# A change to a kernel

A Trainium2 kernel in raw Bass. Each change is traced through the code before it is run; then its result is given, and at the end why.

## The inputs

From the reference program:

~~~python
kernel_name = 'mk_conv_attn_hybrid_d4_conv_nhwc384_r4_16881e'
~~~

The reference program's inputs, by name, type and shape:

~~~text
x: float32 [16, 16, 16, 96]
L0_conv_ln1_w: float32 [96]
L0_conv_ln1_b: float32 [96]
L0_conv_qkv_w: float32 [96, 288]
L0_conv_qkv_b: float32 [288]
L0_conv_proj_w: float32 [96, 96]
L0_conv_proj_b: float32 [96]
L0_conv_rpb_table: float32 [225, 12]
L0_conv_ln2_w: float32 [96]
L0_conv_ln2_b: float32 [96]
L0_conv_mlp_w1: float32 [96, 384]
L0_conv_mlp_b1: float32 [384]
L0_conv_mlp_w2: float32 [384, 96]
L0_conv_mlp_b2: float32 [96]
L1_conv_n1_g: float32 [96]
L1_conv_n1_b: float32 [96]
L1_conv_w_in: float32 [96, 192]
L1_conv_b_in: float32 [192]
L1_conv_k_conv: float32 [3, 3, 1, 192]
L1_conv_on_g: float32 [192]
L1_conv_on_b: float32 [192]
L1_conv_w_out: float32 [192, 96]
L1_conv_b_out: float32 [96]
L1_conv_n2_g: float32 [96]
L1_conv_n2_b: float32 [96]
L1_conv_w1: float32 [96, 384]
L1_conv_b1: float32 [384]
L1_conv_w2: float32 [384, 96]
L1_conv_b2: float32 [96]
L2_attn_Wqkv: float32 [96, 1152]
L2_attn_Wproj: float32 [384, 96]
L2_attn_bproj: float32 [96]
L2_ffn_W1: float32 [384, 96]
L2_ffn_b1: float32 [384]
L2_ffn_W2: float32 [96, 384]
L2_ffn_b2: float32 [96]
L3_attn_Wk: float32 [96, 96]
L3_attn_Wq: float32 [96, 96]
L3_attn_Wv: float32 [96, 96]
L3_attn_Wp: float32 [96, 96]
L3_attn_bp: float32 [96]
L3_ffn_gate_w: float32 [96, 4]
L3_ffn_gate_b: float32 [4]
L3_ffn_w1: float32 [4, 96, 384]
L3_ffn_b1: float32 [4, 384]
L3_ffn_w2: float32 [4, 384, 96]
L3_ffn_b2: float32 [4, 96]
~~~

## The kernel

This version passes the check below. Parts that the changes do not touch are left out, as marked.

~~~python
from contextlib import ExitStack
import numpy as np
import concourse.bass as bass
from concourse import mybir
F32 = mybir.dt.float32
BF16 = mybir.dt.bfloat16
ALU = mybir.AluOpType
ACT = mybir.ActivationFunctionType
AX = mybir.AxisListType
P = 128
IMAGES = 16
SIDE = 16
TOK = SIDE * SIDE
C = 96
TILES = IMAGES * TOK // P
HID = 4 * C
KH = HID // P
LN_EPS = 1e-5
WS = 8
WTOK = WS * WS
H0 = 12
D0 = C // H0
CI = 2 * C
# ... lines 24 to 27 left out
GRID = SIDE + 2
GROUPS = 5
GIMG = IMAGES // GROUPS
GT = 2 * GIMG
# ... lines 32 to 34 left out
def after(eng, sem, count):
    if not isinstance(count, int) or count > 0:
        eng.wait_ge(sem, count)
def alone(eng, k):
    eng.wait_ge(k.started, 1)
def pairs(eng, steps, body):
    for s in range(2):
        body(s, s, s == 0)
    with eng.Fori(1, steps // 2) as g:
        for s in range(2):
            body(g * 2 + s, s, False)
class Core:
# ... lines 47 to 50 left out
    def sb(self, name, shape, dt=F32, ctx=None):
        return (ctx or self.ctx).enter_context(self.nc.sbuf_tensor(name, shape, dt))
    def sems(self, prefix, names):
        self.sem[prefix] = {n: self.nc.alloc_semaphore(name=f"{prefix}_{n}") for n in names.split()}
        self.live += self.sem[prefix].values()
        return self.sem[prefix]
# ... lines 57 to 71 left out
def in_turn(steps, body):
    for n in range(steps):
        body(n, n % 2, n == 0, n == steps - 1)
# ... lines 75 to 79 left out
def halves(pe, out, weights, moving, **flags):
    for i in range(2):
        columns = slice(64 * i, 64 * i + 64)
        last = pe.matmul(out[columns], weights[:, columns], moving, **flags)
    return last
# ... lines 85 to 88 left out
def normalise(pool, k, s, n, count, y, bias, free, tiles=None):
# ... lines 90 to 95 left out
    mean = tiles_of(k.MV, tiles, count)[:, :, 0:1]
# ... lines 97 to 110 left out
def next_first_step(pool, k, s, steps):
    count, bias = k.next_norm
    pool.wait_ge(s["mv"], 4)
    normalise(pool, k, s, steps, count, k.Y[0][:, 0:count, :], bias, steps, 0)
def add_new(dve, k, s, n, count, new):
    x = tiles_of(k.X, n * count, count)
    dve.tensor_tensor(x, x, new, ALU.add).then_inc(s["x"], 1)
def statistics(dve, k, s, n, count, unrolled=True):
    alone(dve, k)
    dve.wait_ge(s["x"], n + 1)
    after(dve, s["mv"], n)
    for t in range(count):
        last = dve.bn_stats(k.stats[:, t, :], k.X[:, bass.ds(n * count + t, 1), :])
    last.then_inc(s["bn"], 1)
    alone(dve, k)
    dve.wait_ge(s["bn"], n + 1)
    if unrolled:
        for t in range(count):
            last = dve.bn_aggr(k.MV[:, n * count + t, :], k.stats[:, t, :])
        last.then_inc(s["mv"], 1)
        return
    for t in range(count):
        last = dve.bn_aggr(k.aggr[:, t, :], k.stats[:, t, :])
    last.then_inc(s["ag"], 1)
    dve.wait_ge(s["ag"], n + 1)
    dve.tensor_copy(tiles_of(k.MV, n * count, count), k.aggr[:, 0:count, :]).then_inc(s["mv"], 1)
def add_and_stats(dve, k, s, n, count, new):
    add_new(dve, k, s, n, count, new)
    statistics(dve, k, s, n, count)
LN_SEMS = "var centred rstd y xb x bn ag mv "
# ... lines 141 to 143 left out
def setup(k, bank, a):
    nc = k.nc
    s = k.sems("set", "x0 x1 x2 x3 w wr pad ones bv bvwp bp cst bias bn ag mv")
    sb = k.sb
    k.X = sb("X", [P, TILES, C])
    k.MV = sb("MV", [P, TILES, 2])
    k.ident = sb("ident", [P, P])
# ... lines 151 to 154 left out
    k.ones = sb("ones", [P, P])
# ... lines 156 to 160 left out
    k.hT = [sb(f"hT{i}", [C, 512]) for i in range(2)]
    loads, table_loads = [], []
    def weight(name, shape, src, dst=None):
# ... lines 164 to 184 left out
    for wx in range(2):
        for qy in range(WS):
            src = bass.AP(tensor=table.tensor, offset=qy * span * H0, ap=[[H0, WS], [span * H0, WS], [1, WS * H0]])
            p0 = wx * WTOK + qy * WS
            table_loads.append((bias0r[p0:p0 + WS].rearrange("q (y x) h -> q y (x h)", y=WS), src))
    def mlp(p, g, b, w1, b1, w2, b2):
        return dict(g=column(p + "g", g), b=column(p + "b", b), w1=weight(p + "w1", [C, HID], w1),
                    b1=weight(p + "b1", [P, KH], b1.rearrange("(k p) -> p k", p=P)),
                    w2=weight(p + "w2", [P, KH, C], w2.rearrange("(k p) c -> p k c", p=P)), b2=row(p + "b2", b2))
# ... lines 194 to 196 left out
    first, loads = loads, k.late
# ... lines 198 to 200 left out
    k.win = sb("w_in", [C, 2 * P])
# ... lines 202 to 204 left out
    k.kconv, k.wout = sb("k_conv", [P, 2, 9]), sb("w_out", [P, 2, C])
    k.stack2 = weight("stack2", [P, CI - P], a["stack2"])
    for j, p0, channels in ((0, 0, slice(0, P)), (1, 0, slice(P, CI)), (1, CI - P, slice(P, CI))):
        rows = slice(p0, p0 + channels.stop - channels.start)
# ... lines 209 to 213 left out
    k.mixer = weight("mixer", [P, 2, TOK], a["mixer"].rearrange("(j p) t -> p j t", p=P))
    k.mlp1 = mlp("m1", a["L1_conv_n2_g"], a["L1_conv_n2_b"], a["L1_conv_w1"], a["L1_conv_b1"],
                 a["L1_conv_w2"], a["L1_conv_b2"])
    wide = [C, PAIRS2, 2, 64]
    k.wq2, k.wk2 = sb("w_q2", wide), sb("w_k2", wide)
    for part, t in enumerate((k.wq2, k.wk2)):
# ... lines 220 to 226 left out
    k.bp2 = row("w_bp2", a["L2_attn_bproj"])
# ... lines 228 to 246 left out
    k.g76, k.g19 = HID // GROUPS, C // GROUPS
    k.less1, k.less2 = sb("f_less1", [k.g76, GROUPS, C]), sb("f_less2", [k.g19, GROUPS, HID])
    k.part = sb("f_part", [P, 2, GROUPS])
    k.mean = sb("f_mean", [P, 2, GROUPS])
    k.f1 = weight("f_w1", [k.g76, GROUPS, C], a["L2_ffn_W1"][0:GROUPS * k.g76, :].rearrange("(g o) c -> o g c", g=GROUPS))
    k.f2 = weight("f_w2", [k.g19, GROUPS, HID], a["L2_ffn_W2"][0:GROUPS * k.g19, :].rearrange("(g o) c -> o g c", g=GROUPS))
    def x_load(eng, image):
        src = a["x"].rearrange("b (y i) w d -> (i w) (b y) d", i=WS)
# ... lines 255 to 272 left out
        pool.tensor_copy(k.bias0[:].rearrange("p h k -> p k h"), bias0r[:, ::-1, :]).then_inc(s["bias"], 1)
# ... lines 274 to 282 left out
        for dst, src in first:
            act.dma_start(dst, src, allow_slow_non_contiguous=True).then_inc(s["w"], 16)
        for dst, src in table_loads:
# ... lines 286 to 301 left out
        last = dve.bn_stats(k.stats[:, 6 + t, :], k.X[:, 2 * i + t, None, :])
# ... lines 303 to 305 left out
        last = dve.bn_aggr(k.MV[:, 2 * i + t, :], k.stats[:, 6 + t, :])
    last.then_inc(s["mv"], 1)
def window_attention(k, bank, begin):
    nc = k.nc
    s = k.sems("wa", LN_SEMS + "late init pad bq T hT qk q kx vp v sc add mx sub exp pt pte av rec a oT oTe pj")
    with ExitStack() as ctx:
        def sb(name, shape, dt=F32):
            return k.sb("wa_" + name, shape, dt, ctx)
# ... lines 314 to 321 left out
        S = [sb(f"s{i}", [P, H0, WTOK]) for i in range(4)]
        mx = [sb(f"mx{i}", [P, H0, 1]) for i in range(4)]
        PT = [sb(f"pt{i}", [P, 2, 3, P]) for i in range(2)]
        rec = sb("rec", [P, H0 // 2, 2, 1])
        A = [sb(f"a{i}", [P, 2, C]) for i in range(2)]
        AT = sb("at", [C, TOK])
        scale = float(D0) ** -0.5
        with nc.Block() as block:
# ... lines 330 to 358 left out
            def _(pe):
# ... lines 360 to 378 left out
                def scores(u):
# ... lines 380 to 385 left out
                    for w in range(2):
                        o = (2 * t + w) * WTOK
                        for g in range(3):
                            rows = slice(32 * g, 32 * g + 32)
# ... lines 390 to 413 left out
                def outputs_t(n):
                    pe.wait_ge(s["a"], 2 * n + 2)
                    pe.wait_ge(s["hT"], min(n + 5, IMAGES))
                    for t in range(2):
                        rows = bank[0][0:C, t * P:(t + 1) * P].rearrange("p (i v c) -> p v i c", i=WS, v=2)
# ... lines 419 to 455 left out
            def _(act):
# ... lines 457 to 477 left out
                def values(n):
                    act.wait_ge(s["vp"], n + 1)
                    after(act, s["av"], 2 * n - 6)
                    for half in range(2):
                        rows = slice(half * WTOK, (half + 1) * WTOK)
                        src = bank[1][rows, 0:4 * C].rearrange("p (v j i d) -> p v j i d", v=4, i=2, d=D0)
# ... lines 484 to 505 left out
            def _(dve):
                def heads_out(u):
                    n, t = u // 2, u % 2
                    dve.wait_ge(s["av"], u + 1)
# ... lines 510 to 512 left out
                    dve.reciprocal(rec[:], o[:, :, 16:18, None]).then_inc(s["rec"], 1)
                    dve.wait_ge(s["rec"], u + 1)
                    dve.tensor_tensor(A[n % 2][:, t, :].rearrange("p (j i d) -> p j i d", j=H0 // 2, i=2),
                                      o[:, :, 0:16].rearrange("p j (i d) -> p j i d", i=2),
                                      rec[:].broadcast_to([P, H0 // 2, 2, D0]), ALU.mult).then_inc(s["a"], 1)
                def residual(n):
                    dve.wait_ge(s["pj"], n + 1)
                    dve.wait_ge(s["xb"], n + 1)
                    add_new(dve, k, s, n, 2, bank[0][:, 0:2 * C].rearrange("p (t c) -> p t c", t=2))
                def keys_by_head(n):
                    dve.wait_ge(s["qk"], n + 1)
                    after(dve, s["sc"], 2 * n - 2)
                    dve.scalar_tensor_tensor(out=kx[n % 2][:], in0=bank[1][0:C, None, TOK:2 * TOK].broadcast_to([C, G4, TOK]),
                                             scalar=k.bk0[:], in1=k.headmask[:, :, None].broadcast_to([C, G4, TOK]),
                                             op0=ALU.add, op1=ALU.mult).then_inc(s["kx"], 1)
                def maxima(u):
                    dve.wait_ge(s["add"], u + 1)
                    dve.tensor_reduce(mx[u % 4][:, :, 0], S[u % 4][:], AX.X, ALU.max).then_inc(s["mx"], 1)
                def biased_scores(u):
                    x = S[u % 4]
                    dve.wait_ge(s["sc"], u + 1)
                    if u == 0:
                        dve.wait_ge(k.sem["set"]["bias"], 1)
                    after(dve, s["pt"], 2 * u - 6)
                    dve.tensor_tensor(x[:].rearrange("p (g j) k -> p g (j k)", g=3), k.banks[:, 3:6, 0:G4 * WTOK],
                                      k.bias0[:].rearrange("p (g j) k -> p g (j k)", g=3), ALU.add).then_inc(s["add"], 1)
# ... lines 539 to 542 left out
                last.then_inc(s["init"], 1)
                dve.wait_ge(s["init"], 1)
# ... lines 545 to 551 left out
                for u in range(FIRST, LAST + 1):
                    n, odd = u // 2, u % 2 == 1
                    if not odd and 0 <= n - 3 < IMAGES:
                        residual(n - 3)
# ... lines 556 to 558 left out
                        keys_by_head(n + 1)
                    if 0 <= u < HALVES:
                        biased_scores(u)
                        maxima(u)
                    if odd and 0 <= n - 3 < IMAGES:
# ... lines 564 to 572 stand in the diff
        with nc.Block() as block:
            @block.gpsimd
            def _(pool):
                k.clear_retired()
                def body(n, slot, first):
                    normalise(pool, k, s, n, 4, k.Y[slot][:, 0:4, :], w["b2"], n - 1)
                pairs(pool, steps, body)
# ... lines 580 to 588 stand in the diff
                                          start=(j == 0), stop=(j == KH - 1))
                    last.then_inc(s["down"], 1)
                def body(n, slot, first):
                    pe.wait_ge(s["y"], n + 1)
                    after(pe, s["hT"], n)
                    for t in range(4):
                        last = pe.transpose(bank[6][0:C, t * P:(t + 1) * P], k.Y[slot][:, t, :], k.ident[:])
                    last.then_inc(s["T"], 1)
                    if not first:
                        down(n - 1, 1 - slot)
                    pe.wait_ge(s["hT"], n + 1)
# ... lines 600 to 606 stand in the diff
                def body(n, slot, first):
                    after(act, s["down"], n - 1)
                    for j in range(KH):
                        act.wait_ge(s["up"], KH * n + j + 1)
                        act.activation(G[slot][:, j, :], bank[3 * slot + j][:], ACT.Gelu, bias=w["b1"][:, j:j + 1]).then_inc(s["gelu"], 1)
                pairs(act, steps, body)
            @block.vector
            def _(dve):
                def residual(n):
                    dve.wait_ge(s["down"], n + 1)
# ... lines 617 to 629 stand in the diff
    s = k.sems("cm", LN_SEMS + "z T hT in p taps acc1 conv ct loc mix bn2 ag2 va2 rs2 of2 z2 zT zTe out diag init")
    with ExitStack() as ctx:
        def sb(name, shape, dt=F32):
            return k.sb("cm_" + name, shape, dt, ctx)
        NARROW = CI - P
        part = (P, NARROW)
        grid = [sb(f"g{i}", [P, 2, GRID, GRID]) for i in range(2)]
        acc = [sb(f"acc{i}", [P, TOK]) for i in range(2)]
        acc1 = sb("accb", [P, TOK])
        diag = sb("diag", [P, 6, NARROW])
# ... lines 640 to 647 stand in the diff
            def _(pool):
                k.clear_retired()
# ... lines 650 to 655 stand in the diff
                pool.wait_ge(s["init"], 1)
                low, high = slice(0, NARROW), slice(NARROW, P)
                column = k.kconv[:, 1, :].rearrange("p (y x) -> p x y", x=3)
                for i in range(2):
                    pool.tensor_tensor(diag[low, 3 * i:3 * i + 3, :], k.stack2[low, None, :].broadcast_to([NARROW, 3, NARROW]),
                                       column[low, 2 * i, :, None].broadcast_to([NARROW, 3, NARROW]), ALU.mult).then_inc(s["diag"], 1)
                pool.tensor_tensor(diag[high, 0:3, :], k.stack2[high, None, :].broadcast_to([NARROW, 3, NARROW]),
                                   column[high, 1, :, None].broadcast_to([NARROW, 3, NARROW]), ALU.mult).then_inc(s["diag"], 1)
                pool.memset(diag[high, 3:6, :], 0.0).then_inc(s["diag"], 1)
                pool.wait_ge(s["diag"], 4)
                def rstd2(n):
                    pool.wait_ge(s["ag2"], n + 1)
                    after(pool, s["z2"], n)
                    pool.tensor_tensor(v2[:], ag2[:, :, 1:2], k.eps[:, 0:2, :], ALU.add).then_inc(s["va2"], 1)
                    pool.tensor_scalar(m2[:, :, 0], ag2[:, :, 0], -1.0, 0.0, ALU.mult, ALU.add).then_inc(s["va2"], 1)
                    pool.wait_ge(s["va2"], 2 * n + 2)
                    pool.tensor_tensor(r2[:], v2[:], k.minus_half[:, 0:2, :], ALU.pow).then_inc(s["rs2"], 1)
                    pool.wait_ge(s["rs2"], n + 1)
                    pool.tensor_tensor(o2[:], m2[:], r2[:], ALU.mult).then_inc(s["of2"], 1)
# ... lines 675 to 681 left out
            @block.tensor
            def _(pe):
                def mix(n):
                    pe.wait_ge(s["loc"], n + 1)
# ... lines 686 to 708 stand in the diff
                    after(pe, s["hT"], n)
                    for t in range(2):
                        last = pe.transpose(bank[0][0:C, t * P:(t + 1) * P], k.Y[slot][:, t, :], k.ident[:])
                    last.then_inc(s["T"], 1)
                def widen(n, slot):
# ... lines 714 to 720 stand in the diff
                    after(pe, s["acc1"], n)
                    for i in range(6):
                        y, single = i % 3, i // 3
                        last = pe.matmul(bank[3][64 * (i % 2):64 * (i % 2) + 64, 0:TOK], diag[:, i, :],
                                         grid[slot][:, 1, y:y + SIDE, 2 * single:2 * single + SIDE],
# ... lines 726 to 732 stand in the diff
                        tok = slice(t * P, (t + 1) * P)
                        pe.transpose(bank[2][:, t * CI:t * CI + P], acc[slot][:, tok], k.ident[:])
                        last = pe.matmul(bank[2][:, t * CI + P:(t + 1) * CI], acc1[:, tok], k.stack2[:], start=True, stop=True)
                    last.then_inc(s["ct"], 1)
# ... lines 737 to 758 stand in the diff
                def zt(n):
                    act.wait_ge(s["zT"], n + 1)
                    after(act, s["out"], n)
                    for j in range(2):
                        n_rows = part[j]
                        last = act.activation(ZT[0:n_rows, j, :, :], bank[5][0:n_rows, j * 2 * P:(j + 1) * 2 * P].rearrange("p (t q) -> p t q", t=2),
                                              ACT.Identity, bias=k.onb[0:n_rows, j:j + 1], scale=k.ong[0:n_rows, j:j + 1])
                    last.then_inc(s["zTe"], 1)
                def tokens(n, slot):
                    act.wait_ge(s["T"], n + 1)
                    after(act, s["in"], n - 1)
                    act.activation(k.hT[slot][:, 0:TOK], bank[0][0:C, 0:TOK], ACT.Identity, bias=k.b3[:], scale=k.g3[:]).then_inc(s["hT"], 1)
                def normalised(n):
# ... lines 772 to 783 stand in the diff
                                              ACT.Identity, bias=k.bin[rows, j:j + 1])
# ... lines 785 to 808 stand in the diff
                    dve.wait_ge(s["mix"], n + 1)
                    after(dve, s["va2"], 2 * n)
                    for t in range(2):
                        last = dve.bn_stats(st2[:, t, :], mixed[n % 2][:, t * CI:(t + 1) * CI])
                    last.then_inc(s["bn2"], 1)
                    alone(dve, k)
                    dve.wait_ge(s["bn2"], n + 1)
                    for t in range(2):
                        last = dve.bn_aggr(ag2[:, t, :], st2[:, t, :])
                    last.then_inc(s["ag2"], 1)
# ... lines 819 to 861 stand in the diff
        A = [sb(f"a{i}", [P, PAIRS2, TOK]) for i in range(2)]
        B = [sb(f"b{i}", [P, PAIRS2, TOK]) for i in range(2)]
        V = [sb(f"v{i}", [P, 2, H2, 64]) for i in range(2)]
        E = [sb(f"e{i}", [P, 2, 2, TOK]) for i in range(4)]
        ET = [sb(f"et{i}", [P, 2, 2, TOK]) for i in range(2)]
        NM = [sb(f"nm{i}", [P, 2, 2]) for i in range(4)]
        SU = [sb(f"su{i}", [P, 2, 2]) for i in range(4)]
        RC = [sb(f"rc{i}", [P, 2, 2, 1]) for i in range(4)]
        OT = [sb(f"ot{i}", [P, PAIRS2, TOK]) for i in range(2)]
        scale = float(D2) ** -0.5
        GROUPS2 = 2 * IMAGES
        CYCLES = GROUPS2 + 2
        FILL = (4, 5, 6, 4)
        def turned(v, i):
            return bank[FILL[2 * (v % 2) + i]].rearrange("p (c q) -> p c q", c=2)
        with nc.Block() as block:
# ... lines 878 to 886 stand in the diff
                    pool.wait_ge(s["rec"], v + 1)
                    e = E[v % 4][:].rearrange("p i c q -> p (i c) q")
# ... lines 889 to 902 stand in the diff
                def scores(v):
                    n, p, b = v // PAIRS2, v % PAIRS2, 2 * (v % 2)
                    if p == 0:
                        pe.wait_ge(s["ea"], 4 * n + 2)
                        pe.wait_ge(s["ed"], 2 * n + 2)
                    after(pe, s["exp"], v - 1)
                    for c in range(2):
                        for i in range(2):
                            rows = slice(64 * i, 64 * i + 64)
                            last = pe.matmul(bank[b + i][:, c * TOK:(c + 1) * TOK], A[n % 2][rows, p, c * P:(c + 1) * P],
                                             B[n % 2][rows, p, :], start=True, stop=True)
                    last.then_inc(s["sc"], 1)
                def tokens(m, c):
                    pe.wait_ge(s["y"], m + 1)
                    after(pe, s["ot"], c - 1)
                    for t in range(2):
                        last = pe.transpose(bank[7][0:C, t * P:(t + 1) * P], k.Y[m % 2][:, t, :], k.ident[:])
                    last.then_inc(s["T"], 1)
                def turn(v, i):
                    c, f = v // 2 + 1, 2 * (v % 2) + i
                    m = (c - 1) // 2 + 1
                    pe.wait_ge(s["nrm"], v + 1)
                    if f == 0 and c % 2 == 1:
                        pe.wait_ge(s["ea"], 4 * m + 1 if m < IMAGES else 4 * m)
                    elif f == 0:
                        after(pe, s["x"], (c - 1) // 2)
                        pe.wait_ge(s["eta"], 2 * c - 2)
                    elif f == 1 and c % 2 == 1:
                        if m < IMAGES:
                            pe.wait_ge(s["ed"], 2 * m + 1)
                        else:
                            pe.wait_ge(s["ea"], 4 * m - 1)
                    elif f == 1:
                        if m < IMAGES:
                            pe.wait_ge(s["ed"], 2 * m + 2)
                        pe.wait_ge(s["etd"], 2 * c - 3)
                    elif f == 2 and c % 2 == 1:
                        pe.wait_ge(s["ea"], 4 * m)
                    elif f == 2:
                        if m < IMAGES:
                            pe.wait_ge(s["ea"], 4 * m + 2)
                        pe.wait_ge(s["etd"], 2 * c - 2)
                    else:
                        pe.wait_ge(s["eta"], 2 * c - 1)
# ... lines 947 to 949 left out
                    last.then_inc(s["et"], 1)
                def project(m, j, b):
# ... lines 952 to 957 left out
                    last.then_inc(s["pj"], 1)
                def out(n):
                    pe.wait_ge(s["ot"], 2 * n + 2)
                    for t in range(2):
                        for p in range(PAIRS2):
                            last = halves(pe, bank[4][:, t * C:(t + 1) * C], OT[n % 2][:, p, t * P:(t + 1) * P], k.wp2[:, p, :],
                                          start=(p == 0), stop=(p == PAIRS2 - 1))
                    last.then_inc(s["out"], 1)
# ... lines 966 to 1022 left out
            def _(act):
                def exps(v):
# ... lines 1025 to 1028 left out
                    for i in range(2):
                        for c in range(2):
                            last = act.activation(E[v % 4][:, i, c, :], bank[b + i][:, c * TOK:(c + 1) * TOK], ACT.Exp,
                                                  bias=NM[v % 4][:, i, c:c + 1], accum_out=SU[v % 4][:, i, c:c + 1])
# ... lines 1033 to 1041 left out
                def project(m, j, b):
# ... lines 1043 to 1049 left out
                    else:
                        after(act, s["av"], 2 * (m - 1))
                        act.activation(V[m % 2][:, j - 4, :, 0:D2], bank[b][:, 0:H2 * D2].rearrange("p (h d) -> p h d", d=D2), ACT.Copy).then_inc(s["ea"], 1)
# ... lines 1053 to 1055 left out
                act.wait_ge(s["init"], 1)
# ... lines 1057 to 1079 left out
            def _(dve):
                def maxima(v):
                    b = 2 * (v % 2)
                    dve.wait_ge(s["sc"], v + 1)
                    after(dve, s["exp"], v - 3)
                    dve.tensor_reduce(NM[v % 4][:], k.banks[:, b:b + 2, :].rearrange("p i (c q) -> p i c q", c=2),
                                      AX.X, ALU.max, negate=True).then_inc(s["nm"], 1)
                def inverse(v):
                    dve.wait_ge(s["exp"], v + 1)
                    after(dve, s["nrm"], v - 3)
                    dve.reciprocal(RC[v % 4][:, :, :, 0], SU[v % 4][:]).then_inc(s["rec"], 1)
                def turned_out(v, i):
                    dve.wait_ge(s["et"], 2 * v + i + 1)
                    after(dve, s["av"], v // 2)
                    dve.tensor_copy(ET[v % 2][:, i, :, :], turned(v, i)).then_inc(s["etd"], 1)
                def project(m, j, b):
                    dve.wait_ge(s["pj"], 6 * m + j + 1)
                    after(dve, s["sc"], PAIRS2 * (m - 1))
                    if j == 1:
                        dve.tensor_scalar(A[m % 2][:, 2:4, :], bank[b][:].rearrange("p (a b) -> p a b", a=2), scale, None, ALU.mult).then_inc(s["ed"], 1)
                    else:
                        dve.tensor_copy(B[m % 2][:, 0:2, :], bank[b][:].rearrange("p (a b) -> p a b", a=2)).then_inc(s["ed"], 1)
                def heads_out(g):
                    n, h = g // 2, g % 2
                    dve.wait_ge(s["av"], g + 1)
                    after(dve, s["out"], n - 1)
                    dve.tensor_copy(OT[n % 2][:, 2 * h:2 * h + 2, :], bank[7].rearrange("p (u q) -> p u q", u=2)).then_inc(s["ot"], 1)
                def residual(n):
# ... lines 1108 to 1121 stand in the diff
                    n, m = c // 2, c // 2 + 1
                    even, turning = c % 2 == 0, 1 <= c <= GROUPS2
                    if 0 <= c - 2 < GROUPS2:
                        heads_out(c - 2)
                    if c < GROUPS2:
# ... lines 1127 to 1133 left out
                    if c < GROUPS2:
                        inverse(2 * c)
                    if even and m < IMAGES:
                        project(m, 1, 5)
                    if not even and n >= 1:
                        residual(n - 1)
                    if c < GROUPS2:
# ... lines 1141 to 1151 stand in the diff
        return k.sb("bf_" + name, shape, dt, ctx)
    w1T = sb("w1T", [C, HID])
    w2T = sb("w2T", [P, KH, C])
    hT = sb("hT", [C, GT * P])
    H = [sb(f"H{i}", [P, KH, GT * P]) for i in range(2)]
    Z = sb("Z", [P, GT, C])
    am, ar, cc = sb("am", [P, 2]), sb("ar", [P, 2]), sb("cc", [P, 2, 4])
    half = GT * P // 2
    def scales(dve, i, g, src, done):
        dve.wait_ge(s[src], g + 1)
        dve.tensor_scalar(cc[:, i, 3:4], ar[:, i:i + 1], EPS_Q, None, ALU.add).then_inc(s[f"top{i}"], 1)
        dve.wait_ge(s[f"top{i}"], g + 1)
        dve.reciprocal(cc[:, i, 0:1], cc[:, i, 3:4]).then_inc(s[f"inv{i}"], 1)
        dve.tensor_scalar(cc[:, i, 1:2], cc[:, i, 3:4], (QB - EPS_Q) / QB, None, ALU.mult)
        dve.tensor_scalar(cc[:, i, 2:3], cc[:, i, 3:4], -(QB - EPS_Q) / QB, None, ALU.mult)
        dve.wait_ge(s[f"inv{i}"], g + 1)
        dve.tensor_scalar(cc[:, i, 0:1], cc[:, i, 0:1], QB, None, ALU.mult).then_inc(s[done], 1)
    def gpsimd(pool):
# ... lines 1170 to 1174 left out
        for g in range(GROUPS):
# ... lines 1176 to 1178 left out
    def tensor(pe):
        def up(g):
            pe.wait_ge(s["hT"], g + 1)
            for j in range(KH):
                for i in range(2):
                    u = 2 * j + i
                    after(pe, s["h"], 6 * g + u - 3)
                    halves(pe, bank[2 + u % 4][:, 0:half], w1T[:, j * P:(j + 1) * P], hT[:, i * half:(i + 1) * half], start=True, stop=True).then_inc(s["up"], 1)
        def down(g):
            pe.wait_ge(s["gelu"], KH * (g + 1))
# ... lines 1189 to 1194 left out
            last.then_inc(s["down"], 1)
        def tokens(g):
# ... lines 1197 to 1200 left out
            last.then_inc(s["T"], 1)
# ... lines 1202 to 1311 left out
def causal_attention(k, bank, ctx, nxt):
    s = k.sem["ca"]
    prev = k.sem["bf"]
    NJ = 4
# ... lines 1316 to 1319 left out
    def sb(name, shape, dt=F32):
        return k.sb("ca_" + name, shape, dt, ctx)
    A = [sb(f"a{i}", [P, R]) for i in range(2)]
    B = [sb(f"b{i}", [P, R]) for i in range(2)]
    V = [sb(f"v{i}", [P, 2 * H3, NJ, 2 * D3]) for i in range(2)]
    Z = [sb(f"z{i}", [P, 2, P]) for i in range(2)]
# ... lines 1326 to 1331 left out
    causalT = sb("ct", [P, P], BF16)
# ... lines 1333 to 1336 left out
    def cols(h, lo, hi):
# ... lines 1338 to 1437 left out
        def out(n, i):
            if i == 0:
                if n == NG - 1:
                    pe.wait_ge(k.sem["ex"]["gate"], 1)
                pe.wait_ge(s["ote"], H3 * (n + 1))
                pe.wait_ge(s["otr"], min(H3 * (n + 1) + 1, UNITS // 2))
            for g in range(3 * i, 3 * i + 3):
                for j in range(NJ):
                    last = pe.matmul(bank[4 + j][0:C, 0:TOK], k.wp3[strip(j), g, :],
                                     OT[n % 2][strip(j)].rearrange("p (t g) -> p g t", g=H3)[:, g, :], start=(g == 0), stop=(g == H3 - 1))
            if i == 1:
                last.then_inc(s["pj"], 1)
# ... lines 1450 to 1535 left out
    def scalar(act):
# ... lines 1537 to 1545 left out
        def project(m, q, b):
# ... lines 1547 to 1551 left out
            src = bank[b][:].rearrange("p (g t) -> p g t", g=2)
# ... lines 1553 to 1562 left out
        def out(n):
            act.wait_ge(s["pj"], n + 1)
            after(act, s["bt"], 2 * n)
            for j in range(NJ):
                act.activation(OC[:, j, :], bank[4 + j][0:C, 0:TOK], ACT.Copy).then_inc(s["oc"], 1)
# ... lines 1568 to 1602 left out
    def vector(dve):
# ... lines 1604 to 1633 left out
        def residual(n, half):
            dve.wait_ge(s["bt"], 2 * n + half + 1)
            dve.wait_ge(s["xb"], n + 1)
            add_new(dve, k, s, 2 * n + half, 4, bank[6 + half][:, 0:4 * C].rearrange("p (t c) -> p t c", t=4))
# ... lines 1638 to 1667 left out
def experts(k, bank, ctx, out):
    s = k.sem["ex"]
    prev = k.sem["ca"]
    steps = TILES // 4
# ... lines 1672 to 1675 left out
    def sb(name, shape, dt=F32):
        return k.sb("ex_" + name, shape, dt, ctx)
# ... lines 1678 to 1686 left out
    def gpsimd(pool):
        def bias(n, slot):
# ... lines 1689 to 1711 left out
        for n, slot, first, last in order:
# ... lines 1713 to 1716 left out
    def tensor(pe):
# ... lines 1718 to 1731 left out
        def up(n, e, slot):
# ... lines 1733 to 1736 left out
        def down(n, e):
# ... lines 1738 to 1754 left out
        for n, slot, first, last in order:
# ... lines 1756 to 1788 left out
        for n, slot, first, last in order:
# ... lines 1790 to 1796 left out
    def vector(dve):
# ... lines 1798 to 1807 left out
        def top2(n, slot):
# ... lines 1809 to 1824 left out
            dve.tensor_reduce(rank[:], gt[:], AX.X, ALU.add).then_inc(s["gate"], 1)
            dve.wait_ge(s["gate"], GATE * n + 11)
            dve.tensor_scalar(rank[:], rank[:], 2.0, None, ALU.is_lt).then_inc(s["gate"], 1)
            dve.wait_ge(s["gate"], GATE * n + 12)
            dve.tensor_tensor(w[:], w[:], rank[:], ALU.mult).then_inc(s["gate"], 1)
            dve.wait_ge(s["gate"], GATE * n + 13)
            dve.tensor_reduce(one[:, :, 0], w[:], AX.X, ALU.add).then_inc(s["gate"], 1)
            dve.wait_ge(s["gate"], GATE * n + 14)
            dve.tensor_scalar(one[:], one[:], 1e-9, None, ALU.add).then_inc(s["gate"], 1)
# ... lines 1834 to 1836 left out
            dve.tensor_tensor(w[:], w[:], one[:].broadcast_to(full), ALU.mult).then_inc(s["gate"], 1)
        def accumulate(n, e, slot):
# ... lines 1839 to 1842 left out
            dve.wait_ge(s["down"], u + 1)
            after(dve, s["acc"], 4 * u)
            for t in range(4):
                x = k.X[:, bass.ds(n * 4 + t, 1), :]
                dve.scalar_tensor_tensor(out=x, in0=bank[4 + e % 2][:, None, t * C:(t + 1) * C], scalar=L[slot][:, t, e:e + 1],
                                         in1=x, op0=ALU.mult, op1=ALU.add).then_inc(s["acc"], 1)
# ... lines 1849 to 1852 left out
        for n, slot, first, last in order:
            if not first:
                accumulate(n - 1, EXPERTS - 1, 1 - slot)
            accumulate(n, 0, slot)
            if not last and not first:
                logits(n + 1, 1 - slot)
            accumulate(n, 1, slot)
            if not last:
                logits(1, 1) if first else top2(n + 1, 1 - slot)
            accumulate(n, 2, slot)
            if first:
                top2(1, 1)
        accumulate(steps - 1, EXPERTS - 1, 1)
    def sync(sp):
        dst = out.rearrange("b (y i) c d -> (i c) (b y) d", y=2)
        for n in range(steps):
            sp.wait_ge(s["acc"], 4 * EXPERTS * (n + 1))
            sp.dma_start(dst[:, 4 * n:4 * n + 4, :], k.X[:, 4 * n:4 * n + 4, :]).then_inc(s["st"], 16)
        sp.wait_ge(s["st"], 16 * steps)
    return Stage(gpsimd, tensor, scalar, vector, sync)
def build(nc, a, out):
    with ExitStack() as ctx:
        k = Core(nc, ctx)
        k.banks = ctx.enter_context(nc.psum_tensor("bank", [P, 8, 512], F32))
# ... lines 1877 to 1883 stand in the diff
            k.end_phase()
        with ExitStack() as own:
            for name, sems in (("bf", BF_SEMS), ("ca", CA_SEMS), ("ex", EX_SEMS)):
                k.sems(name, sems)
# ... lines 1888 to 1909 left out
def constants():
    f = np.float32
    decay, gain = 0.6, 0.4
    d = np.abs(np.arange(SIDE)[:, None] - np.arange(SIDE)[None, :])
    scan = gain * decay ** d * (1 + (d == 0))
    eye = np.eye(SIDE)
    mixer = np.eye(TOK) + 0.25 * (np.kron(eye, scan) + np.kron(scan, eye))
# ... lines 1917 to 1939 left out
~~~

## The check

Each version is built for the chip and then run in the instruction-level simulator with its race detector on. The run must end, and the outputs must be finite and agree with the reference within bounds. A version can fail by a data race, a semaphore race, a deadlock, NaN or inf, wrong values, a read of memory that it has not written, or a refusal by the build. The simulator fills memory that was never written with NaN and refuses most reads of bytes that still belong to an earlier tile.

## Change 1, to the kernel above

~~~diff
--- before.py
+++ after.py
@@ -564,9 +564,9 @@
                         statistics(dve, k, s, n - 3, 2)
                     if odd and 3 <= n + 4 < IMAGES:
                         image_stats(dve, k, k.sem["set"], n + 4)
-def mlp(k, bank, prefix, w):
+def mlp(k, bank, prefix, w, signs=False):
     nc = k.nc
-    s = k.sems(prefix, LN_SEMS + "T hT up gelu down")
+    s = k.sems(prefix, LN_SEMS + "T hT up gelu down" + (" sum total mean less sign" if signs else ""))
     steps = TILES // 4
     with ExitStack() as ctx:
         G = [k.sb(f"{prefix}_G{i}", [P, KH, 512], F32, ctx) for i in range(2)]
@@ -580,9 +580,15 @@
                 next_first_step(pool, k, s, steps)
             @block.tensor
             def _(pe):
+                def totals():
+                    pe.wait_ge(s["sum"], 2)
+                    pe.matmul(bank[7][:, 4 * C:4 * C + 2 * GROUPS], k.ones[:], k.part[:].rearrange("p i g -> p (i g)"),
+                              start=True, stop=True).then_inc(s["total"], 1)
                 def down(n, slot):
+                    after(pe, s["x"], n)
+                    if signs and n == 1:
+                        totals()
                     pe.wait_ge(s["gelu"], KH * (n + 1))
-                    after(pe, s["x"], n)
                     for t in range(4):
                         for j in range(KH):
                             last = halves(pe, bank[7][:, t * C:(t + 1) * C], G[slot][:, j, t * P:(t + 1) * P], w["w2"][:, j, :],
@@ -600,7 +606,8 @@
                     after(pe, s["gelu"], KH * (n - 1))
                     for j in range(KH):
                         halves(pe, bank[3 * slot + j], w["w1"][:, j * P:(j + 1) * P], k.hT[slot][:], start=True, stop=True).then_inc(s["up"], 1)
-                pairs(pe, steps, body)
+                for n in range(steps):
+                    body(n, n % 2, n == 0)
                 down(steps - 1, 1)
             @block.scalar
             def _(act):
@@ -617,13 +624,38 @@
                     dve.wait_ge(s["xb"], n + 1)
                     add_new(dve, k, s, n, 4, bank[7][:, 0:4 * C].rearrange("p (t c) -> p t c", t=4))
                     statistics(dve, k, s, n, 4, unrolled=False)
+                def sums():
+                    for i, (rows, t) in enumerate(((k.g76, k.f1), (k.g19, k.f2))):
+                        dve.tensor_reduce(k.part[0:rows, i, :], t[:], AX.X, ALU.add).then_inc(s["sum"], 1)
+                def means():
+                    dve.wait_ge(s["total"], 1)
+                    dve.wait_ge(s["down"], 2)
+                    for i, (rows, cols) in enumerate(((k.g76, C), (k.g19, HID))):
+                        dve.tensor_scalar(k.mean[:, i, :], bank[7][:, 4 * C + i * GROUPS:4 * C + (i + 1) * GROUPS], 1.0 / (rows * cols), None,
+                                          ALU.mult).then_inc(s["mean"], 1)
+                def signs_of(g):
+                    both = ((0, k.g76, k.f1, k.less1), (1, k.g19, k.f2, k.less2))
+                    dve.wait_ge(s["mean"], 2)
+                    for i, rows, t, less in both:
+                        dve.tensor_scalar(less[:, g, :], t[:, g, :], k.mean[0:rows, i, g:g + 1], None, ALU.is_lt).then_inc(s["less"], 1)
+                    dve.wait_ge(s["less"], 2 * g + 2)
+                    for i, rows, t, less in both:
+                        dve.scalar_tensor_tensor(out=t[:, g, :], in0=t[:, g, :], scalar=k.mean[0:rows, i, g:g + 1], in1=less[:, g, :],
+                                                 op0=ALU.is_gt, op1=ALU.subtract).then_inc(s["sign"], 1)
                 def body(n, slot, first):
                     dve.wait_ge(s["T"], n + 1)
                     after(dve, s["up"], KH * (n - 1))
                     dve.tensor_scalar(k.hT[slot][:], bank[6][0:C, :], w["g"][:], w["b"][:], ALU.mult, ALU.add).then_inc(s["hT"], 1)
+                    if signs and first:
+                        sums()
+                    if signs and n == 2:
+                        means()
                     if not first:
                         residual(n - 1)
-                pairs(dve, steps, body)
+                    if signs and 2 <= n < 2 + GROUPS:
+                        signs_of(n - 2)
+                for n in range(steps):
+                    body(n, n % 2, n == 0)
                 residual(steps - 1)
 def conv_mixer(k, bank):
     nc = k.nc
@@ -640,8 +672,9 @@
         loc = sb("loc", [P, 2, CI])
         st2, ag2 = sb("st2", [P, 2, 6]), sb("ag2", [P, 2, 2])
         v2, r2, m2, o2 = (sb(f"{name}2", [P, 2, 1]) for name in "vrmo")
-        Z = sb("z", [P, 2, CI])
+        Z = sb("z", [P, 2, 2 * P])
         ZT = sb("zT", [P, 2, 2, P])
+        TAPS = 2 * 9
         mixed = (bank[7], bank[4])
         with nc.Block() as block:
             @block.gpsimd
@@ -650,6 +683,8 @@
                 def norm(n, slot):
                     normalise(pool, k, s, n, 2, k.Y[slot][:, 0:2, :], k.bout, n - 1)
                 norm(0, 0)
+                pool.memset(Z[:, :, CI:2 * P], 0.0)
+                pool.memset(ZT[:, 1, :, :], 0.0)
                 for i in range(2):
                     last = pool.memset(grid[i][:], 0.0)
                 last.then_inc(s["init"], 1)
@@ -686,23 +721,23 @@
                     after(pe, s["z2"], n - 1)
                     for t in range(2):
                         for j in range(2):
-                            last = pe.matmul(mixed[n % 2][:, t * CI:(t + 1) * CI], k.mixer[:, j, t * P:(t + 1) * P], loc[:, j, :],
-                                             start=(j == 0), stop=(j == 1))
+                            last = halves(pe, mixed[n % 2][:, t * CI:(t + 1) * CI], k.mixer[:, j, t * P:(t + 1) * P], loc[:, j, :],
+                                          start=(j == 0), stop=(j == 1))
                     last.then_inc(s["mix"], 1)
                 def back(n):
                     pe.wait_ge(s["z2"], n + 1)
                     after(pe, s["zTe"], n)
                     for j in range(2):
                         for t in range(2):
-                            last = pe.transpose(bank[5][0:part[j], (2 * j + t) * P:(2 * j + t + 1) * P], Z[:, t, j * P:j * P + part[j]], k.ident[:])
+                            last = pe.transpose(bank[5][:, (2 * j + t) * P:(2 * j + t + 1) * P], Z[:, t, j * P:(j + 1) * P], k.ident[:])
                     last.then_inc(s["zT"], 1)
                 def out(n):
                     pe.wait_ge(s["zTe"], n + 1)
                     after(pe, s["x"], n)
                     for t in range(2):
                         for j in range(2):
-                            last = pe.matmul(bank[6][:, t * C:(t + 1) * C], ZT[0:part[j], j, t, :], k.wout[0:part[j], j, :],
-                                             start=(j == 0), stop=(j == 1))
+                            last = halves(pe, bank[6][:, t * C:(t + 1) * C], ZT[:, j, t, :], k.wout[:, j, :],
+                                          start=(j == 0), stop=(j == 1))
                     last.then_inc(s["out"], 1)
                 def tokens(n, slot):
                     pe.wait_ge(s["y"], n + 1)
@@ -714,7 +749,7 @@
                     pe.wait_ge(s["hT"], n + 1)
                     after(pe, s["p"], n)
                     for j in range(2):
-                        last = pe.matmul(bank[1][:, j * TOK:(j + 1) * TOK], k.win[:, j * P:(j + 1) * P], k.hT[slot][:, 0:TOK], start=True, stop=True)
+                        last = halves(pe, bank[1][:, j * TOK:(j + 1) * TOK], k.win[:, j * P:(j + 1) * P], k.hT[slot][:, 0:TOK], start=True, stop=True)
                     last.then_inc(s["in"], 1)
                 def taps(n, slot):
                     pe.wait_ge(s["p"], n + 1)
@@ -726,7 +761,7 @@
                                          start=(i < 2), stop=(i > 3), skip_group_check=True)
                     last.then_inc(s["taps"], 1)
                 def conv_t(n, slot):
-                    pe.wait_ge(s["conv"], 9 * (n + 1))
+                    pe.wait_ge(s["conv"], TAPS * (n + 1))
                     pe.wait_ge(s["acc1"], n + 1)
                     after(pe, s["loc"], n)
                     for t in range(2):
@@ -737,22 +772,22 @@
                 tokens(0, 0)
                 widen(0, 0)
                 pe.wait_ge(s["diag"], 4)
-                for n in range(IMAGES + 2):
+                for n in range(IMAGES + 3):
                     slot = n % 2
+                    if 1 <= n <= IMAGES:
+                        conv_t(n - 1, 1 - slot)
                     if n + 1 < IMAGES:
                         tokens(n + 1, 1 - slot)
+                    if n >= 3:
+                        back(n - 3)
                     if 1 <= n <= IMAGES:
                         mix(n - 1)
-                    if n >= 2:
-                        back(n - 2)
                     if n < IMAGES:
                         taps(n, slot)
                     if n + 1 < IMAGES:
                         widen(n + 1, 1 - slot)
-                    if n >= 2:
-                        out(n - 2)
-                    if n < IMAGES:
-                        conv_t(n, slot)
+                    if n >= 3:
+                        out(n - 3)
             @block.scalar
             def _(act):
                 act.wait_ge(s["init"], 1)
@@ -772,12 +807,12 @@
                     act.wait_ge(s["of2"], n + 1)
                     after(act, s["zT"], n)
                     for t in range(2):
-                        last = act.activation(Z[:, t, :], mixed[n % 2][:, t * CI:(t + 1) * CI], ACT.Identity, bias=o2[:, t, :], scale=r2[:, t, :])
+                        last = act.activation(Z[:, t, 0:CI], mixed[n % 2][:, t * CI:(t + 1) * CI], ACT.Identity, bias=o2[:, t, :], scale=r2[:, t, :])
                     last.then_inc(s["z2"], 1)
                 def widened(n, slot):
                     act.wait_ge(s["in"], n + 1)
                     after(act, s["taps"], n - 1)
-                    after(act, s["conv"], 9 * (n - 1))
+                    after(act, s["conv"], TAPS * (n - 1))
                     for rows, j, x in ((slice(0, P), 0, 1), (slice(0, NARROW), 1, 1), (slice(NARROW, P), 1, 0)):
                         last = act.activation(grid[slot][rows, j, 1:1 + SIDE, x:x + SIDE],
                                               bank[1][rows, j * TOK:(j + 1) * TOK].rearrange("p (i c) -> p i c", c=SIDE),
@@ -785,24 +820,24 @@
                     last.then_inc(s["p"], 1)
                 tokens(0, 0)
                 widened(0, 0)
-                for n in range(IMAGES + 2):
+                for n in range(IMAGES + 3):
                     slot = n % 2
-                    if n >= 2:
-                        normalised(n - 2)
+                    if 1 <= n <= IMAGES:
+                        act.wait_ge(s["ct"], n)
+                        after(act, s["mix"], n - 1)
+                        act.activation(loc[:], bank[2][:, 0:2 * CI].rearrange("p (t c) -> p t c", t=2), ACT.Copy).then_inc(s["loc"], 1)
                     if n + 1 < IMAGES:
                         tokens(n + 1, 1 - slot)
-                    if n >= 2:
-                        zt(n - 2)
+                    if n >= 3:
+                        zt(n - 3)
+                    if 2 <= n <= IMAGES + 1:
+                        normalised(n - 2)
                     if n < IMAGES:
                         act.wait_ge(s["taps"], n + 1)
                         after(act, s["ct"], n)
                         act.activation(acc1[:], bank[3][:, 0:TOK], ACT.Copy).then_inc(s["acc1"], 1)
                     if n + 1 < IMAGES:
                         widened(n + 1, 1 - slot)
-                    if n < IMAGES:
-                        act.wait_ge(s["ct"], n + 1)
-                        after(act, s["mix"], n)
-                        act.activation(loc[:], bank[2][:, 0:2 * CI].rearrange("p (t c) -> p t c", t=2), ACT.Copy).then_inc(s["loc"], 1)
             @block.vector
             def _(dve):
                 def norm2(n):
@@ -819,43 +854,38 @@
                 def residual(n):
                     dve.wait_ge(s["out"], n + 1)
                     dve.wait_ge(s["xb"], n + 1)
-                    add_and_stats(dve, k, s, n, 2, bank[6][:, 0:2 * C].rearrange("p (t c) -> p t c", t=2))
-                def body(n, slot, first, last):
+                    add_new(dve, k, s, n, 2, bank[6][:, 0:2 * C].rearrange("p (t c) -> p t c", t=2))
+                def body(n, slot):
                     dve.wait_ge(s["p"], n + 1)
                     after(dve, s["ct"], n - 1)
-                    o = acc[slot][:].rearrange("p (i c) -> p i c", c=SIDE)
+                    o = acc[slot][:].rearrange("p (h i c) -> p h i c", h=2, c=SIDE)
                     for tap in range(9):
-                        if tap == 1 and n >= 3:
-                            residual(n - 3)
-                        if tap == 4 and not first:
+                        if tap == 1 and n >= 4:
+                            residual(n - 4)
+                        if tap == 3 and n >= 4:
+                            statistics(dve, k, s, n - 4, 2)
+                        if tap == 6 and n >= 1:
                             norm2(n - 1)
                         y, x = divmod(tap, 3)
-                        src = grid[slot][:, 0, y:y + SIDE, x:x + SIDE]
                         kk = k.kconv[:, 0, tap:tap + 1]
-                        if tap == 0:
-                            dve.tensor_scalar(o, src, kk, None, ALU.mult).then_inc(s["conv"], 1)
-                        else:
-                            after(dve, s["conv"], 9 * n + tap)
-                            dve.scalar_tensor_tensor(out=o, in0=src, scalar=kk, in1=o, op0=ALU.mult, op1=ALU.add).then_inc(s["conv"], 1)
-                in_turn(IMAGES, body)
-                residual(IMAGES - 3)
-                norm2(IMAGES - 1)
-                residual(IMAGES - 2)
-                residual(IMAGES - 1)
-def centre_weights(pool, k, s):
-    pool.wait_ge(s["sum"], 2)
-    pool.partition_all_reduce(k.mean[:].rearrange("p i g -> p (i g)"), k.part[:].rearrange("p i g -> p (i g)"), P,
-                              bass.bass_isa.ReduceOp.add).then_inc(s["total"], 1)
-    pool.wait_ge(s["total"], 1)
-    for i, (n, w, cols) in enumerate(((k.g76, k.f1, C), (k.g19, k.f2, HID))):
-        pool.tensor_scalar(k.mean[:, i, :], k.mean[:, i, :], 1.0 / (n * cols), 0.0, ALU.mult, ALU.add).then_inc(s["mean"], 1)
-    pool.wait_ge(s["mean"], 2)
-    for i, (n, w, cols) in enumerate(((k.g76, k.f1, C), (k.g19, k.f2, HID))):
-        pool.tensor_tensor(w[:], w[:], k.mean[0:n, i, :, None].broadcast_to([n, GROUPS, cols]), ALU.subtract).then_inc(s["centre"], 1)
-        pool.wait_ge(s["centre"], i + 1)
+                        for h in range(2):
+                            top = y + h * SIDE // 2
+                            src = grid[slot][:, 0, top:top + SIDE // 2, x:x + SIDE]
+                            if tap == 0:
+                                dve.tensor_scalar(o[:, h], src, kk, None, ALU.mult).then_inc(s["conv"], 1)
+                            else:
+                                dve.wait_ge(s["conv"], TAPS * n + 2 * tap + h - 1)
+                                dve.scalar_tensor_tensor(out=o[:, h], in0=src, scalar=kk, in1=o[:, h], op0=ALU.mult, op1=ALU.add).then_inc(s["conv"], 1)
+                for n in range(IMAGES):
+                    body(n, n % 2)
+                for n in range(IMAGES - 4, IMAGES):
+                    if n == IMAGES - 3:
+                        norm2(IMAGES - 1)
+                    residual(n)
+                    statistics(dve, k, s, n, 2)
 def full_attention(k, bank):
     nc = k.nc
-    s = k.sems("fa", LN_SEMS + "sum total mean centre less sign init T hT pj ea ed sc nm exp rec nrm et eta etd av ot out")
+    s = k.sems("fa", LN_SEMS + "init T hT pj ea ed sc nm exp rec nrm et eta etd av ot out")
     with ExitStack() as ctx:
         def sb(name, shape, dt=F32):
             return k.sb("fa_" + name, shape, dt, ctx)
@@ -878,9 +908,6 @@
             @block.gpsimd
             def _(pool):
                 k.clear_retired()
-                for t in V:
-                    last = pool.memset(t[:], 0.0)
-                last.then_inc(s["init"], 1)
                 def norm(m):
                     normalise(pool, k, s, m, 2, k.Y[m % 2][:, 0:2, :], k.bp2, m - 1)
                 def probabilities(v):
@@ -889,14 +916,15 @@
                     r = RC[v % 4][:].rearrange("p i c o -> p (i c) o")
                     pool.tensor_tensor(e, e, r.broadcast_to([P, 4, TOK]), ALU.mult).then_inc(s["nrm"], 1)
                 norm(0)
+                for t in V:
+                    last = pool.memset(t[:], 0.0)
+                last.then_inc(s["init"], 1)
                 norm(1)
                 for c in range(GROUPS2):
                     if c % 2 == 0 and c // 2 + 2 < IMAGES:
                         norm(c // 2 + 2)
                     for u in range(2):
                         probabilities(2 * c + u)
-                    if c == 6:
-                        centre_weights(pool, k, s)
                 next_first_step(pool, k, s, IMAGES)
             @block.tensor
             def _(pe):
@@ -1108,14 +1136,6 @@
                     dve.wait_ge(s["out"], n + 1)
                     dve.wait_ge(s["xb"], n + 1)
                     add_new(dve, k, s, n, 2, bank[4][:, 0:2 * C].rearrange("p (t c) -> p t c", t=2))
-                def signs(g):
-                    dve.wait_ge(s["centre"], 2)
-                    for w, less in ((k.f1, k.less1), (k.f2, k.less2)):
-                        dve.tensor_scalar(less[:, g, :], w[:, g, :], 0.0, None, ALU.is_lt).then_inc(s["less"], 1)
-                    dve.wait_ge(s["less"], 2 * g + 2)
-                    for w, less in ((k.f1, k.less1), (k.f2, k.less2)):
-                        dve.scalar_tensor_tensor(out=w[:, g, :], in0=w[:, g, :], scalar=0.0, in1=less[:, g, :],
-                                                 op0=ALU.is_gt, op1=ALU.subtract).then_inc(s["sign"], 1)
                 project(0, 1, 5)
                 project(0, 2, 6)
                 for c in range(CYCLES):
@@ -1141,11 +1161,6 @@
                         inverse(2 * c + 1)
                     if not even and n >= 1:
                         statistics(dve, k, s, n - 1, 2)
-                    if c in (1, 2):
-                        rows, w = ((k.g76, k.f1), (k.g19, k.f2))[c - 1]
-                        dve.tensor_reduce(k.part[0:rows, c - 1, :], w[:], AX.X, ALU.add).then_inc(s["sum"], 1)
-                    if GROUPS2 - GROUPS <= c < GROUPS2:
-                        signs(c - GROUPS2 + GROUPS)
 def binary_ffn(k, bank, ctx, nxt):
     s = k.sem["bf"]
     def sb(name, shape, dt=F32):
@@ -1877,7 +1892,7 @@
         bank = [k.banks[:, i, :] for i in range(8)]
         begin = setup(k, bank, a)
         phases = ((window_attention, (begin,), None), (mlp, ("ml0", k.mlp0), (4, k.mlp0["b2"])), (conv_mixer, (), (2, k.bout)),
-                  (mlp, ("ml1", k.mlp1), (4, k.mlp1["b2"])), (full_attention, (), (2, k.bp2)))
+                  (mlp, ("ml1", k.mlp1, True), (4, k.mlp1["b2"])), (full_attention, (), (2, k.bp2)))
         for i, (phase, more, norm) in enumerate(phases):
             k.next_norm = phases[i + 1][2] if phase is not full_attention else (GT, None)
             phase(k, bank, *more)
~~~

### Trace

1. Hunks in order.
 - `mlp` gains `signs` and five semaphores.
 - PE gains `totals()` (bank 7, columns 384 to 393); in `down` the `x` wait moves above the `gelu` wait.
 - The PE and DVE `pairs` loops become Python loops.
 - DVE gains `sums`, `means`, `signs_of`.
 - `conv_mixer`: Z is padded to 256 columns, `TAPS` is 18, and Z and ZT gain memsets.
 - `mix`, `out` and `widen` use `halves`; `back` transposes full 128-column blocks.
 - The PE and ACT loops become 19 trips in a new order.
 - DVE splits each tap into two halves; `residual`, `statistics` and `norm2` move.
 - `full_attention` loses the centring and signs; the V memset moves below `norm(0)`.
 - `build` passes `True` to the second mlp.

2. `mlp` semaphore names. `LN_SEMS` ends in a space and the addition begins with one, so no names fuse. mlp0 creates none of the five, and every use sits behind `signs`.

3. Can `totals` damage bank 7? 4*96 = 384 and 384+10 = 394, below 512 fp32. The Trainium skill (PSUM) says a starting matmul clears the written-bits of the whole bank on its quadrants. It runs in `down(1)` after `x` >= 1, so residual(0) has read bank 7 and down(0) is finished. Later starts clear bits, not data, so columns 384 to 393 keep the totals while down(1) writes 0 to 383.

4. Does `means` collide with PE? It waits `total` 1 and `down` 2, so PE has finished down(1). The next bank 7 write is down(2), behind `x` >= 2. That comes from residual(1), queued on DVE after `means` in body 2, and VectorE is strict FIFO. Ups use banks 0 to 5 and transposes bank 6. Closed.

5. Could body 2 deadlock? PE body 2 issues T(3), then down(1): `x` >= 1 comes from DVE body 1, `sum` 2 from body 0, `gelu` 6 from ACT body 1. DVE body 2 needs T 3, then issues hT before `means`. PE needs hT(3) only after down(1). There is no cycle. The last trip, down(7), needs `x` 7 from residual(6) in DVE body 7.

6. `signs_of(g)` runs for n = 2 to 6, g = 0 to 4. It waits `mean` 2, then `less` 2g+2, the exact count of both streams. `(t > mean) - (t < mean)` is the old sign of the centred weight. The pointer scalar `k.mean[0:rows, i, g:g+1]` is [rows,1], and all operands start at partition 0. The totals come from `k.ones` against `k.part`. The removed all-reduce read all 128 partitions of `k.part`, but its zeroing is in left-out lines, as is the fill of `k.ones`. f1 and f2 enter the same late list as mlp1's weights; the wait on that list is also unseen.

7. Zero padding. Pool memsets Z[:, :, 192:256], ZT[:, 1] and then the grids, with `init` on the last. Each Q7 core takes its share in order, and completion needs all eight cores, so `init` covers the earlier memsets. ACT waits `init` before writing ZT[0:64,1] and Z[.., 0:192]. PE reads Z behind `z2` and ZT behind `zTe`, both ACT increments after that wait. Does `out` read unwritten weights? `k.wout[:, 1, :]` now spans rows 64 to 127. The setup loop visits `(1, CI - P, slice(P, CI))`, which is those rows, but lines 209 to 213 are left out. If wout were not filled there, `out` would read memory that was not written, and the zeros in ZT would not excuse it. It is declared beside `k.kconv`, whose upper rows the passing code reads, but that does not prove it is filled. This stays a residual risk.

8. `halves` writes partitions 0:64 and 64:128, which are different quadrants. In `mix`, j=0 starts both halves and j=1 accumulates into them; t=1 starts only after t=0 is complete. `widen` slices `k.win` into 64 columns twice. `back` fills bank 5 columns 0 to 511 on 128 rows, and `zt` reads only rows 0 to 63 for j=1.

9. Tap counts. Half h of tap k follows (k-1, h), which is increment 2(k-1)+h+1 = 2k+h-1. For n=0, tap 1 the waits are 1 and 2; for tap 8, h=1 the wait is 16 and its own increment is 18. `conv_t(n)` waits 18(n+1). `widened(n+1)` waits 18n, so body(n-1) has left that grid slot. Grid rows reach y+8+8 = 18 at y=2, equal to `GRID`.

10. PE and ACT at a middle trip, n = 5.
 - conv_t(4): `conv` 90, `acc1` 5 and `loc` 4 come from earlier trips.
 - ACT loc(4): `ct` 5 and `mix` 4. PE tokens(6) and ACT tokens(6) follow.
 - back(2): `z2` 3 from normalised(2) in ACT trip 4, `zTe` 2 from trip 4.
 - mix(4): `loc` 5 and `z2` 3. Its bank last held image 2, now consumed.
 - zt(2): `zT` 3, `out` 2. normalised(3): `of2` 4 from norm2(3) in DVE body 4, `zT` 3, so single-buffered Z is free.
 - taps(5): `p` 6, `acc1` 5. ACT acc1(5): `taps` 6, `ct` 5, so conv_t(4) has read `acc1`.
 - widen(6): `hT` 7, `p` 6. out(2): `zTe` 3 and `x` 2 from residual(1) in body 5.
 Every wait points to an earlier trip or an earlier line of this one.

11. DVE body 5: residual(1) needs `out` 2 from PE trip 4; statistics(1) follows at tap 3; norm2(4) at tap 6 needs `mix` 5, PE's current trip. mix(4) needs conv_t(4), which needs body 4 only. First trips: at n=0 conv_t, back and out are skipped, and body 0 needs `p` 1 from `widened(0, 0)`.

12. Last trips. DVE's tail is residual(12), norm2(15), residual(13), residual(14), residual(15). PE trip 16 does conv_t(15), back(13), mix(15), out(13) with `x` 13 from residual(12). norm2(15) needs mix(15) and stands before residual(13). ACT trip 17 does zt(14), then normalised(15). PE trips 17 and 18 do back and out of 14 and 15; out(15) needs `x` 15 from residual(14), which waits `out` 15. All counts reach 16. Pool's rstd2 loop is left out, but it is unchanged and images arrive in the same order.

13. Does an overwrite slip in? acc[slot] waits `ct` n-1, meaning conv_t(n-2) is done. `st2` and `ag2` wait `va2` 2n. `k.stats` waits `mv` n, and the image order of `bn` and `mv` is unchanged.

14. `full_attention`: ACT still waits `init` 1 before its V work, and `norm(0)` does not use V, so the move makes no cycle. The printed code there no longer names the removed semaphores. The removed waits guarded only centring, which mlp1 now completes a phase earlier. Z grows by 512 bytes per partition; the space total cannot be formed.

15. Weighing. No printed line yields a race, cycle or wrong count. The riskiest new printed access is DVE's `means` read of bank 7; down(2)'s `after(pe, s["x"], n)` closes it. The open point is the fill of `k.wout` rows 64 to 127, in unseen lines. The forecast is a pass.

Verdict before the run: it passes the check (chance of passing: 77 in 100).

### Result

The version passed the check. It also gave the right result on a Trainium2 chip.

## Why change 1 passed

A near version failed with a data race:

~~~text
PsumBankConflict: PSUM bank conflict (core 0): PE WRITE(bank) and the earlier DVE READ(bank) both use PSUM bank 7, partitions 0-31, and nothing orders them: the earlier instruction is DVE instruction #851 and engine PE is only synchronized with DVE instructions through #840.
Prior Instruction I-6620 : DVE TensorScalarPtr out=[dt.float32@f_mean_set+5:[[10, 128], [1, 5]]] in=[dt.float32@bank_set+3973:[[4096, 128], [1, 5]], 0.00013706140350877192] op0=AluOpType.mult reverse0=False op1=AluOpType.bypass reverse1=False apply_transpose=False is_tensor_scalar_addr=False is_scalar_tensor_tensor=False is_tensor_tensor_scan=False negate_second_output=False  update:S[ml1_mean]++1
[cut]
~~~

From that version to this one:

~~~diff
--- before.py
+++ after.py
@@ -630,4 +630,5 @@
                 def means():
                     dve.wait_ge(s["total"], 1)
+                    dve.wait_ge(s["down"], 2)
                     for i, (rows, cols) in enumerate(((k.g76, C), (k.g19, HID))):
                         dve.tensor_scalar(k.mean[:, i, :], bank[7][:, 4 * C + i * GROUPS:4 * C + (i + 1) * GROUPS], 1.0 / (rows * cols), None,
@@ -646,10 +647,10 @@
                     after(dve, s["up"], KH * (n - 1))
                     dve.tensor_scalar(k.hT[slot][:], bank[6][0:C, :], w["g"][:], w["b"][:], ALU.mult, ALU.add).then_inc(s["hT"], 1)
-                    if not first:
-                        residual(n - 1)
                     if signs and first:
                         sums()
                     if signs and n == 2:
                         means()
+                    if not first:
+                        residual(n - 1)
                     if signs and 2 <= n < 2 + GROUPS:
                         signs_of(n - 2)
~~~

The easiest place to break is bank 7 in the second `mlp`. `means` reads its columns 384 to 393 while `down` writes columns 0 to 383. The Trainium skill (PSUM) says two engines in one bank and quadrant collide even at disjoint columns.

Two lines close it. `dve.wait_ge(s["down"], 2)` keeps `means` behind down(1). The call `means()` stands before `residual(n - 1)`, so at n = 2 both reads precede the add that takes `x` to 2. The next writer, down(2), stands behind `after(pe, s["x"], n)`. VectorE's queue is strict FIFO by the same page.

The near version called `residual` first. Its add could release down(2) while `means` was still to come. The message fits: the read is at bank offset 3973 = 7*512 + 384 + 5, so it is the i = 1 read of `means`; the factor 1/7296 fits both reads, since 76*96 = 19*384. If waits are not numbered, nine instructions (four `bn_stats`, four `bn_aggr`, one copy) and the first read stand between #840 and #851, so #840 is likely residual(1)'s add and the PE write likely down(2).

With `residual` first, its own `down` wait covered `means`; moved ahead, `means` needs that wait itself. Moving it without the wait was not run.

The trace in hindsight. The forecast was right. Step 4 decided it, naming both the `down` wait and `residual(1)` queued after `means`; step 15 quotes only the PE half of that chain.

Step 14 is false in "guarded only centring, which mlp1 now completes": the removed `dve.wait_ge(s["less"], 2 * g + 2)` guarded the sign step, and mlp1 centres nothing, since it compares the weights with `k.mean` directly.

Steps 6 and 7 left open the filling of `k.part`, `k.ones` and `k.wout` rows 64 to 127, and the wait for f1 and f2; step 12 left open Pool's rstd2 loop and step 14 the space total. All rest on left-out lines. The passing result settles that none of them fails this check, and the chip's right result is separate evidence for the chip.

To carry over. When a small result is parked in spare columns of a PSUM bank that another engine keeps rewriting, check that its reads come before the increment that releases the next write to that bank, and after the wait for the previous one.
